# A change to a kernel

A Trainium2 kernel in raw Bass for eight cores. Each change is traced through the code before it is run; then its result is given, and at the end why.

## The inputs

From the reference program:

~~~python
kernel_name = 'mk_adaln_d1_jaxref_1024_3e96fd'
def setup_inputs(seed: int = 0):
    np.random.seed(seed)
    _w = jnp.asarray
    def _L0_attn_setup():
        import jax, jax.numpy as jnp
        import numpy as np
        B, N, DIM = (2, 2048, 1024)
        H = 16
        HD = DIM // H
        key = jax.random.key(seed)
        ks = jax.random.split(key, 4)
        x = jax.random.normal(ks[0], (B, N, DIM), dtype=jnp.float32)
        w_qkv = jax.random.normal(ks[1], (DIM, 3 * DIM), dtype=jnp.float32) / np.sqrt(DIM)
        w_proj = jax.random.normal(ks[2], (DIM, DIM), dtype=jnp.float32) / np.sqrt(DIM)
        b_proj = jax.random.normal(ks[3], (DIM,), dtype=jnp.float32) * 0.01
        return {'x': x, 'w_qkv': w_qkv, 'w_proj': w_proj, 'b_proj': b_proj}
    _L0_attn_in = _L0_attn_setup()
    def _L0_ffn_setup():
        import jax, jax.numpy as jnp
        import numpy as np
        BLOCK = 16
        _GRID = jnp.array([0.0, 0.5, 1.0, 1.5, 2.0, 3.0, 4.0, 6.0], dtype=jnp.float32)
        _MID = jnp.array([0.25, 0.75, 1.25, 1.75, 2.5, 3.5, 5.0], dtype=jnp.float32)
        def fp4_quant_dequant(x):
            shape = x.shape
            xb = x.reshape(shape[:-1] + (shape[-1] // BLOCK, BLOCK))
            scale = jnp.max(jnp.abs(xb), axis=-1, keepdims=True) / 6.0
            scale = jnp.maximum(scale, jnp.float32(1e-12))
            xn = xb / scale
            idx = jnp.searchsorted(_MID, jnp.abs(xn))
            q = _GRID[idx] * jnp.sign(xn) * scale
            return q.reshape(shape)
        def fp4_linear(x, w):
            xq = fp4_quant_dequant(x)
            wq = fp4_quant_dequant(w)
            return jnp.einsum('bsk,nk->bsn', xq, wq)
        key = jax.random.key(seed)
        k1, k2, k3, k4 = jax.random.split(key, 4)
        H, I = (1024, 2816)
        x = jax.random.normal(k1, (4, 4096, H), dtype=jnp.float32)
        w_gate = jax.random.normal(k2, (I, H), dtype=jnp.float32) * 0.02
        w_up = jax.random.normal(k3, (I, H), dtype=jnp.float32) * 0.02
        w_down = jax.random.normal(k4, (H, I), dtype=jnp.float32) * 0.02
        return {'x': x, 'w_gate': w_gate, 'w_up': w_up, 'w_down': w_down}
    _L0_ffn_in = _L0_ffn_setup()
    _L0_c = _w((lambda *s: np.random.randn(*s).astype(np.float32) * 0.05)(4, 1024))
    _L0_wmod = _w((lambda *s: np.random.randn(*s).astype(np.float32) * 0.05)(1024, 6 * 1024) * (1024 ** -0.5))
    _d = {
        "L0_attn_x": _L0_attn_in["x"],
        "L0_attn_w_qkv": _L0_attn_in["w_qkv"],
        "L0_attn_w_proj": _L0_attn_in["w_proj"],
        "L0_attn_b_proj": _L0_attn_in["b_proj"],
        "L0_ffn_w_gate": _L0_ffn_in["w_gate"],
        "L0_ffn_w_up": _L0_ffn_in["w_up"],
        "L0_ffn_w_down": _L0_ffn_in["w_down"],
        "L0_c": _L0_c,
        "L0_wmod": _L0_wmod,
    }
    _x0 = _d["L0_attn_x"]
    _d["L0_attn_x"] = jax.random.normal(jax.random.fold_in(jax.random.key(seed), 1), (4, 4096, 1024), dtype=_x0.dtype)
    del _x0
    return _d
~~~

## The kernel

This version passes the check below. Parts that the changes do not touch are left out, as marked.

~~~python
import contextlib
import numpy as np
import concourse.bass as bass
import concourse.mybir as mybir
from concourse.bass_utils import run_bass_kernel_spmd
F32 = mybir.dt.float32
BF16 = mybir.dt.bfloat16
I32 = mybir.dt.int32
ALU = mybir.AluOpType
AF = mybir.ActivationFunctionType
AX = mybir.AxisListType.X
P = 128
N, D, NH, FI = 4096, 1024, 16, 2816
SL = 512
T = N // 2
KC = D // P
NSL = N // SL
KT = N // P
FIC = FI // P
QS = 512
NQS = T // QS
TH = T // 2
NPP = NH // 2
NB = NPP * NQS
QN = 2048
NMP = 16
HG = [(0, 8), (8, 8), (16, 4), (20, 2)]
def build():
    nc = bass.Bass("TRN2", target_bir_lowering=False)
    x_in = nc.dram_tensor("x", [D, N], F32, kind="ExternalInput").ap()
    wqkv_in = nc.dram_tensor("wqkv", [D, 3 * D], F32, kind="ExternalInput").ap()
    wproj_in = nc.dram_tensor("wproj", [D, D], F32, kind="ExternalInput").ap()
    bproj_in = nc.dram_tensor("bproj", [P, KC], F32, kind="ExternalInput").ap()
    cvec_in = nc.dram_tensor("cvec", [P, D], F32, kind="ExternalInput").ap()
    wmod_in = nc.dram_tensor("wmod", [P, 6 * KC, D], F32, kind="ExternalInput").ap()
    wgate_in = nc.dram_tensor("wgate", [P, KC, FI], F32, kind="ExternalInput").ap()
    wup_in = nc.dram_tensor("wup", [P, KC, FI], F32, kind="ExternalInput").ap()
    wdown_in = nc.dram_tensor("wdown", [P, FIC, D], F32, kind="ExternalInput").ap()
    ident_in = nc.dram_tensor("ident", [P, P], F32, kind="ExternalInput").ap()
    ind_in = nc.dram_tensor("ind", [4, P], F32, kind="ExternalInput").ap()
    out_dram = nc.dram_tensor("out", [D, T], F32, kind="ExternalOutput").ap()
    vscr = nc.dram_tensor("vscr", [NPP, P, KT, 130], BF16, kind="Internal").ap()
    sscr = nc.dram_tensor("sscr", [2, 1024], F32, kind="Internal").ap()
    rscr = nc.dram_tensor("rscr", [2, 2, 1024], BF16, kind="Internal").ap()
    wq_dr = nc.dram_tensor("wq_dr", [33, P, QN], BF16, kind="Internal").ap()
# ... lines 46 to 48 left out
    vscr_k = vscr.rearrange("a p k m -> k p a m")
    es = contextlib.ExitStack()
    def sb(name, shape, dt, stack=None):
        return (stack or es).enter_context(nc.sbuf_tensor(name, shape, dt))
    def psum(name, parts, free, stack):
        banks = -(-free * 4 // 2048)
        return stack.enter_context(nc.psum_tensor(name, [parts, banks * 512], F32))
    def sem(name):
        return es.enter_context(nc.semaphore(name))
    def sems(name, n):
        return [sem(f"{name}{i}") for i in range(n)]
# ... lines 60 to 64 left out
    modc = sb("modc", [P, 6 * KC], F32)
# ... lines 66 to 85 left out
        wm = sb("wm", [P, 2 * KC, D], F32, mA)
# ... lines 87 to 100 left out
    with contextlib.ExitStack() as m1:
        wv_sb = sb("wv", [P, KC, D], BF16, m1)
        xb1 = sb("xbf", [P, KC, SL], BF16, m1)
        rstd1 = sb("rstdf", [P, SL], F32, m1)
        nmr1 = sb("nmrf", [P, SL], F32, m1)
        csil = sb("csil", [P, D], F32, m1)
        xs = [sb(f"xs{i}", [P, KC, SL], F32, m1) for i in range(3)]
        xsq1 = sb("xsqf", [P, KC, SL], BF16, m1)
        vst = [sb(f"vst{i}", [P, NH * 65], BF16, m1) for i in range(2)]
        scr1 = sb("scr1", [P, 2, D], F32, m1)
        mean1 = [psum(f"mean1_{i}", P, SL, m1) for i in range(2)]
        ex21 = [psum(f"ex21_{i}", P, SL, m1) for i in range(2)]
        v_ps = [psum(f"v_ps{i}", P, 512, m1) for i in range(2)]
        aux = [psum(f"aux{i}", P, 512, m1) for i in range(2)]
    with contextlib.ExitStack() as m3:
        O = sb("O", [P, KC, T], BF16, m3)
        vb = [sb(f"vb{i}", [P, KT, 130], BF16, m3) for i in range(2)]
        pbuf = [sb(f"pb{i}", [P, 1024], BF16, m3) for i in range(4)]
        wtile = [sb(f"wtile{i}", [P, QN], F32, m3) for i in range(2)]
        wqp = sb("wqp", [P, QN], F32, m3)
        wqr = sb("wqr", [P, QN], BF16, m3)
        wqs = [sb(f"wqs{i}", [P, 512], F32, m3) for i in range(2)]
        wout = [sb(f"wout{i}", [P, QN], BF16, m3) for i in range(2)]
        sst = [sb(f"sst{i}", [P, 1024], F32, m3) for i in range(2)]
        s_ps = [psum(f"s_ps{i}", P, 1024, m3) for i in range(2)]
        pv_ps = psum("pv_ps", 65, 1024, m3)
# ... lines 127 to 147 left out
    WP = ([(src[:, :, 256 * j:256 * (j + 1)], 8, 256, wq_dr[2 * j + u])
# ... lines 149 to 152 left out
             for m in range(2)])
    NWP = len(WP)
    WD0 = [22, 26, 30, 32]
    YB = [(2, 3, 2, 4) if b % 4 < 3 else (1, 2, 1, 7) for b in range(NB)]
    PIECE_BLOCK = [min((2 * NMP + 1 + 9 * (i + 1) - 1) // 11, NB - 1) for i in range(NWP)]
    s_bar = sem("s_bar")
    d_cc, d_bp, d_id, d_ind = sem("d_cc"), sem("d_bp"), sem("d_id"), sem("d_ind")
    d_wm = sems("d_wm", 4)
    d_x = sems("d_x", 3)
    d_wv = sem("d_wv")
    d_wqk = sems("d_wqk", 2)
    s_silu, s_mod, s_cast, s_xsq, s_stat, s_m2a, s_vara, s_rsa, s_ya, s_h = (
        sem(n) for n in ("s_silu", "s_mod", "s_cast", "s_xsq", "s_stat", "s_m2a", "s_vara", "s_rsa", "s_ya", "s_h"))
    s_one, s_v, s_vd, s_va_ = sem("s_one"), sem("s_v"), sem("s_vd"), sem("s_va_")
    d_vs = sems("d_vs", 2)
    s_prj, s_pev, s_sq, s_nrm, s_nmx = (sem(n) for n in ("s_prj", "s_pev", "s_sq", "s_nrm", "s_nmx"))
    s_kq, s_ktr, s_kp, s_kb, s_negc = (sem(n) for n in ("s_kq", "s_ktr", "s_kp", "s_kb", "s_negc"))
    d_v = sems("d_v", 2)
    s_S, s_E, s_PV, s_oev = (sem(n) for n in ("s_S", "s_E", "s_PV", "s_oev"))
    d_s1, d_s2, d_s3, d_s4 = sems("d_s1_", 2), sems("d_s2_", 2), sems("d_s3_", 2), sems("d_s4_", 2)
    s_rec, s_bc, s_on = sem("s_rec"), sem("s_bc"), sem("s_on")
# ... lines 174 to 177 left out
        sem(n) for n in ("s_xb", "s_st", "s_m2", "s_va", "s_rs2", "s_y", "s_h2", "s_h2q"))
# ... lines 179 to 181 left out
    def barrier(e, k):
        e.drain().then_inc(s_bar, 1)
        e.wait_ge(s_bar, 5 * k)
    def act_table(e, set_id):
        e.add_instruction(mybir.InstLoadActFuncSet(
            name=nc.get_next_instruction_name(), act_func_set_id=set_id, ins=[], outs=[]))
    TI = [(w, s) for s in range(4) for w in (1, 0)] + [(1, s) for s in range(4, NSL)]
    T0 = [2 * s if s < 4 else 4 + s for s in range(NSL)] + [12]
    NU = 2 * FIC
    HP = [(c0, n, m) for c0, n in HG for m in range(n // 2)]
    HP0 = [0, 4, 8, 10, 11]
    def prog_sync(e):
        e.dma_start(csil[:], cvec_in[:]).then_inc(d_cc, 16)
        e.dma_start(xs[0][:], xr[:, :, 0:SL]).then_inc(d_x[0], 16)
        for i in range(2):
            e.dma_start(wm[:, 4 * i:4 * (i + 1), :], wmod_in[:, 4 * i:4 * (i + 1), :]).then_inc(d_wm[i], 16)
        e.dma_start(ident[:], ident_in[:]).then_inc(d_id, 16)
        e.dma_start(bpcol[:], bproj_in[:]).then_inc(d_bp, 16)
        for s in range(1, 3):
            e.dma_start(xs[s][:], xr[:, :, SL * s:SL * (s + 1)]).then_inc(d_x[s], 16)
        def store_v(kt):
            e.wait_ge(s_vd, kt + 1)
            e.wait_ge(s_va_, kt + 1)
            e.dma_start(vscr_k[kt], vst[kt % 2][:].rearrange("p (a m) -> p a m", a=NPP)).then_inc(d_vs[kt % 2], 16)
        for s in range(NSL):
            if s + 3 < NSL:
                e.wait_ge(s_h, s + 1)
                e.dma_start(xs[s % 3][:], xr[:, :, SL * (s + 3):SL * (s + 4)]).then_inc(d_x[s % 3], 16)
            for kt in range(4 * s, 4 * s + 4):
                store_v(kt)
        for i in range(2):
            e.wait_ge(d_vs[i], 16 * (KT // 2))
        barrier(e, 1)
        def load_v(pp):
            e.dma_start(vb[pp % 2][:], vscr[pp]).then_inc(d_v[pp % 2], 16)
        def gather_sums(k):
            b = k % 2
            e.wait_ge(s_oev, k + 1)
            e.dma_start(sscr[b:b + 1, :], sst[b][64:65, :]).then_inc(d_s1[b], 16)
            e.wait_ge(d_s1[b], 16 * (k // 2 + 1))
            e.dma_start(rsum[b][:], sscr[b].rearrange("(p j) -> p j", j=8)).then_inc(d_s2[b], 16)
        def spread_rec(k):
            b = k % 2
            e.wait_ge(s_rec, k + 1)
            e.dma_start(rscr[b].rearrange("t (p j) -> p t j", j=8), rhl[b][:]).then_inc(d_s3[b], 16)
            e.wait_ge(d_s3[b], 16 * (k // 2 + 1))
            e.dma_start(rrow[b][:], rscr[b].rearrange("t (h n) -> (t h) n", h=2)).then_inc(d_s4[b], 16)
# ... lines 229 to 252 left out
        def load_gu(n):
            th, j = divmod(n, 11)
            if n >= 2:
                e.wait_ge(s_gu, NU * ((n - 2) // 11) + 4 * ((n - 2) % 11) + 4)
            e.dma_start(wgu[n % 2][:], wq_dr[2 * j:2 * j + 2].rearrange("u p n -> p u n")).then_inc(d_wg[n % 2], 16)
# ... lines 258 to 281 left out
    def prog_gpsimd(e):
        e.dma_start(ind4[:], ind_in[:]).then_inc(d_ind, 16)
        def load_wqk(pp):
            if pp >= 2:
                e.wait_ge(s_prj, 12 * (pp - 1))
            for u in range(2):
                e.dma_start(wqk[pp % 2][:, :, P * u:P * (u + 1)],
                            wqkv_r[:, :, D * u + P * pp:D * u + P * (pp + 1)]).then_inc(d_wqk[pp % 2], 16)
        for i in range(4):
            e.wait_ge(d_wm[i], 16)
        e.dma_start(wv_sb[:], wqkv_r[:, :, 2 * D:3 * D]).then_inc(d_wv, 16)
        load_wqk(0)
        load_wqk(1)
        barrier(e, 1)
        def load_piece(i):
            if i >= 2:
                e.wait_ge(s_pq, i - 1)
            if i < NMP:
                e.dma_start(wtile[i % 2][:].rearrange("p (r k) -> p r k", r=2),
                            wmod_in[:, 2 * KC + 2 * i:2 * KC + 2 * i + 2, :]).then_inc(d_pw[i % 2], 16)
            else:
                src, n, w, _ = WP[i - NMP]
                e.dma_start(wtile[i % 2][:, 0:n * w].rearrange("p (c n) -> p c n", c=n),
                            src).then_inc(d_pw[i % 2], 16)
        nxt = 0
        for pp in range(NPP):
            if pp + 2 < NPP:
                load_wqk(pp + 2)
            if pp == NPP - 1:
                e.wait_ge(s_S, KT * NQS * (NPP - 1))
                for kc in range(KC):
                    e.dma_start(wpj[kc], wproj_in[P * kc:P * (kc + 1), :]).then_inc(d_wpj, 16)
# ... lines 314 to 317 left out
        barrier(e, 3)
    def prog_scalar(e):
        act_table(e, 18)
        for i in range(2, 4):
            e.dma_start(wm[:, 4 * i:4 * (i + 1), :], wmod_in[:, 4 * i:4 * (i + 1), :]).then_inc(d_wm[i], 16)
        e.wait_ge(d_cc, 16)
        e.activation(csil[:], csil[:], AF.Silu).then_inc(s_silu, 1)
        act_table(e, 6)
        def squares(s):
            e.wait_ge(d_x[s % 3], 16 * (s // 3 + 1))
            if s >= 1:
                e.wait_ge(s_stat, s)
            e.activation(xsq1[:], xs[s % 3][:], AF.Square).then_inc(s_xsq, 1)
        def rstd_first(s):
            e.wait_ge(s_stat, s + 1)
            if s >= 1:
                e.wait_ge(s_ya, 4 * s)
            e.activation(rstd1[:], mean1[s % 2][:], AF.Square).then_inc(s_m2a, 1)
            e.wait_ge(s_vara, s + 1)
            e.activation(rstd1[:], rstd1[:], AF.Ln, bias=eps5[:], scale=1.0)
            e.drain()
            e.activation(rstd1[:], rstd1[:], AF.Exp, scale=-0.5).then_inc(s_rsa, 1)
        def affine(s, g):
            e.wait_ge(s_ya, 4 * s + g + 1)
            for c in (2 * g, 2 * g + 1):
                i = e.activation(h[:, c, SL * s:SL * (s + 1)], xs[s % 3][:, c, :], AF.Identity,
                                 bias=sa[:, c:c + 1], scale=ca1[:, c:c + 1])
            if g == 3:
                i.then_inc(s_h, 1)
        def evict_v(kt):
            e.wait_ge(s_v, 2 * kt + 2)
            if kt >= 2:
                e.wait_ge(d_vs[kt % 2], 16 * (kt // 2))
            e.copy(vst[kt % 2][:].rearrange("p (h m) -> p h m", m=65)[:, 8:16, 0:64],
                   v_ps[1][:].rearrange("p (h m) -> p h m", m=64)).then_inc(s_va_, 1)
        def bound(pp):
            e.wait_ge(s_kb, pp + 1)
            e.activation(nsq[:], aux[1][:, 256:257], AF.Ln, bias=eps30[:], scale=1.0)
            e.drain()
            e.activation(nsq[:], nsq[:], AF.Exp, scale=0.5)
            e.drain()
            e.activation(negc[pp % 2][:], nsq[:], AF.Identity, scale=-0.125).then_inc(s_negc, 1)
        squares(0)
        rstd_first(0)
        e.wait_ge(s_mod, 1)
        for g in range(4):
            affine(0, g)
        squares(1)
        e.wait_ge(s_one, 1)
        for s in range(NSL):
            nxt = s + 1 < NSL
# ... lines 369 to 384 left out
        for b in range(NB):
            pp, qs = divmod(b, NQS)
            for kt in range(KT):
                G = KT * b + kt
                e.wait_ge(s_S, G + 1)
                if G >= 4:
                    e.wait_ge(s_PV, G - 3)
                e.activation(pbuf[G % 4][:], s_ps[G % 2][:], AF.Exp,
                             bias=negc[pp % 2][:], scale=0.125).then_inc(s_E, 1)
                if qs == NQS - 1 and kt == 29 and pp + 1 < NPP:
                    bound(pp + 1)
        barrier(e, 2)
        def moments(jj):
            qs, oc = divmod(jj, KC)
            xs = x_own[:, oc, QS * qs:QS * (qs + 1)]
            e.wait_ge(s_pjev, jj + 1)
            if jj >= 2:
                e.wait_ge(s_st, jj - 1)
            e.copy(xb[jj % 2][:], xs)
            e.activation(xsq[jj % 2][:], xs, AF.Square).then_inc(s_xb, 1)
        def rstd_of(qs):
            b = qs % 2
            e.wait_ge(s_st, KC * (qs + 1))
            if qs >= 2:
                e.wait_ge(s_y, 2 * (qs - 1))
            e.activation(rstd[b][:], mean_ps[b][:], AF.Square).then_inc(s_m2, 1)
            e.wait_ge(s_va, qs + 1)
            e.activation(rstd[b][:], rstd[b][:], AF.Ln, bias=eps5[:], scale=1.0)
            e.drain()
            e.activation(rstd[b][:], rstd[b][:], AF.Exp, scale=-0.5).then_inc(s_rs2, 1)
        def modulate(k):
            y = (qt, qp)[k % 2][:].rearrange("p (c n) -> p c n", c=KC)
            e.wait_ge(s_y, k + 1)
            for c in range(KC):
                i = e.activation(h2q[:, c, 256 * k:256 * (k + 1)], y[:, c, :], AF.Identity,
                                 bias=sbm[:, c:c + 1], scale=cb1[:, c:c + 1])
            i.then_inc(s_h2, 1)
# ... lines 422 to 440 left out
    def prog_vector(e):
        def quant(x_ap, out_ap, n, w, t, p, r, s6, rc):
            t3, p3, r3 = (v.rearrange("p (c n) -> p c n", c=n) for v in (t, p, r))
            m, sh = s6[:, 0:w], rc[:, 0:w]
            e.tensor_reduce(m, x_ap.rearrange("p c n -> p n c"), AX, ALU.max, apply_absolute_value=True)
            e.drain()
            yield
            step = 1
            while step < 16 // n:
                e.stream_shuffle(sh, m, [q ^ step for q in range(32)])
                e.drain()
                e.tensor_tensor(m, m, sh, ALU.max)
                e.drain()
                step *= 2
            e.tensor_scalar(m, m, 1.0 / 6.0, 1e-12, ALU.mult, ALU.max)
            e.drain()
            yield
            e.reciprocal(sh, m)
            e.drain()
            yield
            e.tensor_tensor(t3, x_ap, sh[:, None, :].broadcast_to([P, n, w]), ALU.mult)
            e.drain()
            yield
            e.tensor_scalar(p.bitcast(I32), t.bitcast(I32), 0x7fffffff, None, ALU.bitwise_and)
            e.drain()
            yield
            e.tensor_scalar(p, p, 1.0001, 4194304.0, ALU.max, ALU.mult)
            e.drain()
            yield
            e.tensor_tensor(t, t, p, ALU.add)
            e.drain()
            yield
            e.tensor_tensor(r, t, p, ALU.subtract)
            e.drain()
            yield
            e.tensor_tensor(out_ap, r3, m[:, None, :].broadcast_to([P, n, w]), ALU.mult)
            e.drain()
            yield
# ... lines 479 to 483 left out
        e.drain()
        e.memset(ind2[0:64, 0:1], 1.0)
        e.memset(ind2[64:128, 1:2], 1.0)
        for b in range(2):
            i = e.memset(vst[b][:].rearrange("p (h m) -> p h m", m=65)[:, :, 64:65], 1.0)
        i.then_inc(s_one, 1)
        def cast(s):
            e.wait_ge(d_x[s % 3], 16 * (s // 3 + 1))
            if s >= 1:
                e.wait_ge(s_stat, s)
            e.tensor_copy(xb1[:], xs[s % 3][:]).then_inc(s_cast, 1)
        def variance(s):
            e.wait_ge(s_m2a, s + 1)
            e.tensor_tensor(rstd1[:], ex21[s % 2][:], rstd1[:], ALU.subtract).then_inc(s_vara, 1)
            e.wait_ge(s_rsa, s + 1)
            e.scalar_tensor_tensor(nmr1[:], mean1[s % 2][:], -1.0, rstd1[:], ALU.mult, ALU.mult)
            e.drain()
        def normalise1(s, g):
            y = xs[s % 3][:, 2 * g:2 * g + 2, :]
            if g == 0:
                e.wait_ge(s_xsq, s + 1)
            e.tensor_tensor(y, y, rstd1[:, None, :].broadcast_to([P, 2, SL]), ALU.mult)
            e.drain()
            e.tensor_tensor(y, y, nmr1[:, None, :].broadcast_to([P, 2, SL]), ALU.add).then_inc(s_ya, 1)
        def evict_v(kt):
            e.wait_ge(s_v, 2 * kt + 1)
            if kt >= 2:
                e.wait_ge(d_vs[kt % 2], 16 * (kt // 2))
            e.tensor_copy(vst[kt % 2][:].rearrange("p (h m) -> p h m", m=65)[:, 0:8, 0:64],
                          v_ps[0][:].rearrange("p (h m) -> p h m", m=64)).then_inc(s_vd, 1)
        def evict_tile(t):
            pp, i = divmod(t, 12)
            w, s = TI[i]
            dst = (qb, kb)[w][pp % 2][:, SL * s:SL * (s + 1)]
            e.wait_ge(s_prj, t + 1)
            e.tensor_copy(dst, aux[t % 2][:]).then_inc(s_pev, 1)
            e.drain()
            if t >= 2:
                e.wait_ge(s_nrm, t - 1)
            e.tensor_tensor(sq[t % 2][:], dst, dst, ALU.mult).then_inc(s_sq, 1)
        def norm_max(t):
            pp, i = divmod(t, 12)
            w, s = TI[i]
            col = s if w else 8 + s
            e.wait_ge(s_nrm, t + 1)
            e.tensor_reduce(nall[pp % 2][:, col:col + 1], aux[t % 2][:, 0:8], AX, ALU.max).then_inc(s_nmx, 1)
        def pair_max(pp):
            e.drain()
            e.tensor_reduce(kq[:, 0:1], nall[pp % 2][:, 0:8], AX, ALU.max)
            e.tensor_reduce(kq[:, 1:2], nall[pp % 2][:, 8:12], AX, ALU.max).then_inc(s_kq, 1)
        def pair_product(pp):
            e.wait_ge(s_ktr, pp + 1)
            e.tensor_reduce(smallf[0:1, 0:2], aux[1][0:1, 0:256].rearrange("o (a n) -> o a n", a=2), AX, ALU.max)
            e.drain()
            e.tensor_tensor(smallf[0:1, 2:3], smallf[0:1, 0:1], smallf[0:1, 1:2], ALU.mult).then_inc(s_kp, 1)
        cast(0)
        e.wait_ge(s_silu, 1)
        for r in range(0, 2 * KC, 2):
            if r % 4 == 0:
                e.wait_ge(d_wm[r // 4], 16)
            e.tensor_tensor(scr1[:], wm[:, r:r + 2, :], csil[:, None, :].broadcast_to([P, 2, D]), ALU.mult)
            e.drain()
            e.tensor_reduce(modc[:, r:r + 2], scr1[:], AX, ALU.add)
            e.drain()
        e.drain()
        e.tensor_scalar(ca1[:], modc[:, KC:2 * KC], 1.0, None, ALU.add).then_inc(s_mod, 1)
        variance(0)
        for g in range(4):
# ... lines 552 to 577 left out
        def side_work():
            for i in range(NMP):
                e.wait_ge(d_pw[i % 2], 16 * (i // 2 + 1))
                j = 2 * KC + 2 * i
                prod = wqp[:].rearrange("p (r k) -> p r k", r=2)
                e.tensor_tensor(prod, wtile[i % 2][:].rearrange("p (r k) -> p r k", r=2),
                                csil[:, None, :].broadcast_to([P, 2, D]), ALU.mult).then_inc(s_pq, 1)
                e.drain()
                yield
                e.tensor_reduce(modc[:, j:j + 2], prod, AX, ALU.add)
                e.drain()
                yield
            e.drain()
            e.tensor_scalar(cb1[:], modc[:, 4 * KC:5 * KC], 1.0, None, ALU.add)
            for lo, dst in ((2 * KC, gacol), (5 * KC, gbcol)):
                src, sg = modc[:, lo:lo + KC], smallf[:, 8:8 + KC]
                e.scalar_tensor_tensor(dst[:], src, -1.0, src, ALU.mult, ALU.max)
                e.tensor_scalar(sg, src, 0.0, 2.0, ALU.is_ge, ALU.mult)
                e.drain()
                e.tensor_scalar(sg, sg, -1.0, None, ALU.add)
                e.tensor_scalar(dst[:], dst[:], 0.25, None, ALU.max)
                e.drain()
                e.tensor_tensor(dst[:], dst[:], sg, ALU.mult)
                e.drain()
            e.wait_ge(d_bp, 16)
            e.tensor_tensor(gabp[:], gacol[:], bpcol[:], ALU.mult)
            yield
            for i in range(NWP):
                _, n, w, _ = WP[i]
                j = NMP + i
                e.wait_ge(d_pw[j % 2], 16 * (j // 2 + 1))
                if i >= 2:
                    e.wait_ge(d_pws[i % 2], 16 * (i // 2))
                x3, o3 = (v[:, 0:n * w].rearrange("p (c n) -> p c n", c=n) for v in (wtile[j % 2], wout[i % 2]))
                steps = quant(x3, o3, n, w, wtile[j % 2][:, 0:n * w], wqp[:, 0:n * w], wqr[:, 0:n * w],
                              wqs[0][:], wqs[1][:])
                for _ in range(8):
                    next(steps)
                    yield
                next(steps)
                e.memset(smallf[0:1, 16:17], 0.0).then_inc(s_pq, 1)
                e.memset(smallf[0:1, 17:18], 0.0).then_inc(s_pwq, 1)
                yield
        def evict_block(k):
            pp, qs = divmod(k, NQS)
            e.wait_ge(s_PV, KT * (k + 1))
            for hi in range(2):
                e.tensor_copy(O[64 * hi:64 * hi + 64, pp, QS * qs:QS * (qs + 1)],
                              pv_ps[0:64, 512 * hi:512 * (hi + 1)])
            e.tensor_copy(sst[k % 2][64:65, :], pv_ps[64:65, :]).then_inc(s_oev, 1)
        def reciprocals(k):
            b = k % 2
            e.wait_ge(d_s2[b], 16 * (k // 2 + 1))
            e.reciprocal(rf[:], rsum[b][:])
            e.drain()
            e.tensor_copy(rhl[b][:, 0, :], rf[:])
            e.drain()
            e.tensor_tensor(rhl[b][:, 1, :], rf[:], rhl[b][:, 0, :], ALU.subtract).then_inc(s_rec, 1)
        def scale_block(k):
            pp, qs = divmod(k, NQS)
            o = O[:, pp, QS * qs:QS * (qs + 1)]
            e.wait_ge(s_bc, k + 1)
            e.tensor_tensor(o, o, aux[k % 2][:], ALU.mult).then_inc(s_on, 1)
        side = side_work()
        for b in range(NB):
            pp, qs = divmod(b, NQS)
            t = 12 * (pp + 1) + 3 * qs
            tiles = pp + 1 < NPP
            if b >= 1:
                evict_block(b - 1)
            if tiles:
                evict_tile(t)
            for _ in range(YB[b][0]):
                next(side, None)
            if b >= 1:
                reciprocals(b - 1)
            if tiles:
                norm_max(t)
                evict_tile(t + 1)
            for _ in range(YB[b][1]):
                next(side, None)
            if tiles:
                evict_tile(t + 2)
                norm_max(t + 1)
            for _ in range(YB[b][2]):
                next(side, None)
            if b >= 1:
                scale_block(b - 1)
            if tiles:
                norm_max(t + 2)
                if qs == NQS - 1:
                    pair_max(pp + 1)
                    pair_product(pp + 1)
            if b >= NB - 3:
                e.wait_ge(d_xr, 16 * NQS)
                for c in range(3 * (b - NB + 3), min(3 * (b - NB + 3) + 3, KC)):
                    e.tensor_scalar(x_own[:, c, :], x_own[:, c, :], gabp[:, c:c + 1], None, ALU.add)
            for _ in range(YB[b][3]):
                next(side, None)
        for _ in side:
            pass
        evict_block(NB - 1)
        barrier(e, 2)
        def residual(jj):
            qs, oc = divmod(jj, KC)
            xs = x_own[:, oc, QS * qs:QS * (qs + 1)]
            e.wait_ge(s_pj, jj + 1)
            e.scalar_tensor_tensor(xs, pj_ps[jj % 2][:], gacol[:, oc:oc + 1], xs,
                                   ALU.mult, ALU.add).then_inc(s_pjev, 1)
        def spread(qs):
            b = qs % 2
            e.wait_ge(s_m2, qs + 1)
            e.tensor_tensor(rstd[b][:], ex2_ps[b][:], rstd[b][:], ALU.subtract).then_inc(s_va, 1)
            e.wait_ge(s_rs2, qs + 1)
            e.scalar_tensor_tensor(nmr[b][:], mean_ps[b][:], -1.0, rstd[b][:], ALU.mult, ALU.mult)
            e.drain()
        def normalise(k):
            b, lo = (k // 2) % 2, 256 * (k % 2)
            y = (qt, qp)[k % 2][:].rearrange("p (c n) -> p c n", c=KC)
            if k >= 2:
                e.wait_ge(s_h2, k - 1)
            e.tensor_tensor(y, x_own[:, :, 256 * k:256 * (k + 1)],
                            rstd[b][:, None, lo:lo + 256].broadcast_to([P, KC, 256]), ALU.mult)
            e.drain()
            e.tensor_tensor(y, y, nmr[b][:, None, lo:lo + 256].broadcast_to([P, KC, 256]),
                            ALU.add).then_inc(s_y, 1)
# ... lines 704 to 720 left out
        def quant_x(k):
            xs = h2q[:, :, 256 * k:256 * (k + 1)]
            yield from quant(xs, xs, KC, 256, qt[:], qp[:], qr[:], qs_[0][:], qs_[1][:])
            e.memset(smallf[0:1, 9:10], 0.0).then_inc(s_h2q, 1)
        def quant_h(k):
            c0, n, m = HP[k]
            w = QN // n
            hs = hq[:, c0:c0 + n, w * m:w * (m + 1)]
            yield from quant(hs, hs, n, w, qt[:], qp[:], qr[:], qs_[0][:], qs_[1][:])
            e.memset(smallf[0:1, 10:11], 0.0).then_inc(s_hq, 1)
        def multiply(n):
            th, u = divmod(n, NU)
            c, s = divmod(u, 2)
            e.wait_ge(s_si, n + 1)
            if th == 1 and u == 0:
                e.wait_ge(s_dn, KC)
            e.tensor_tensor(hq[:, c, QS * s:QS * (s + 1)], silu_sb[n % 2][:], u_ps[n % 2][:],
                            ALU.mult).then_inc(s_mu, 1)
        def down(m):
            th, oc = divmod(m, KC)
            e.wait_ge(s_dn, m + 1)
            for s in range(2):
                xs = x_own[:, oc, TH * th + QS * s:TH * th + QS * (s + 1)]
                e.scalar_tensor_tensor(xs, dn_ps[2 * (m % 2) + s][:], gbcol[:, oc:oc + 1], xs,
                                       ALU.mult, ALU.add).then_inc(s_res, 1)
        def chain(gens):
            for g in gens:
                yield from g
        for _ in chain([quant_x(k) for k in range(4)]):
# ... lines 750 to 765 left out
    def prog_tensor(e):
# ... lines 767 to 776 left out
        def value(kt, half):
            if kt >= 1:
                e.wait_ge((s_vd, s_va_)[half], kt)
            for kc in range(KC):
                i = e.matmul(v_ps[half][:], h[:, kc, P * kt:P * (kt + 1)], wv_sb[:, kc, 512 * half:512 * (half + 1)],
                             start=(kc == 0), stop=(kc == KC - 1))
            i.then_inc(s_v, 1)
        def project(t, lo, hi):
            pp, i = divmod(t, 12)
            w, s = TI[i]
            if lo == 0:
                e.wait_ge(d_wqk[pp % 2], 32 * (pp // 2 + 1))
                if t >= 2:
                    e.wait_ge(s_nmx, t - 1)
                if pp >= 1 and i == 1:
                    e.wait_ge(s_negc, pp)
            for kc in range(lo, hi):
                j = e.matmul(aux[t % 2][:], wqk[pp % 2][:, kc, P * w:P * (w + 1)], h[:, kc, SL * s:SL * (s + 1)],
                             start=(kc == 0), stop=(kc == KC - 1))
            if hi == KC:
                j.then_inc(s_prj, 1)
        def norm(t):
            e.wait_ge(s_sq, t + 1)
            for u in range(4):
                i = e.matmul(aux[t % 2][:, 2 * u:2 * u + 2], sq[t % 2][:, P * u:P * (u + 1)], ind2[:],
                             start=True, stop=True)
            i.then_inc(s_nrm, 1)
        def pair_rows(pp):
            e.wait_ge(s_kq, pp + 1)
            for u in range(2):
                i = e.matmul(aux[1][0:1, P * u:P * (u + 1)], kq[:, u:u + 1], ident[:], start=True, stop=True)
            i.then_inc(s_ktr, 1)
        def pair_spread(pp):
            e.wait_ge(s_kp, pp + 1)
            e.matmul(aux[1][:, 256:257], ones1x[:], smallf[0:1, 2:3], start=True, stop=True).then_inc(s_kb, 1)
# ... lines 812 to 830 left out
        def score(G):
            b, kt = divmod(G, KT)
            pp, qs = divmod(b, NQS)
            u = pp % 2
            if b % NQS == 0 and kt == 0:
                e.wait_ge(s_pev, 12 * (pp + 1))
            if G >= 2:
                e.wait_ge(s_E, G - 1)
            e.matmul(s_ps[G % 2][:, 0:512], kb[u][0:64, P * kt:P * (kt + 1)],
                     qb[u][0:64, QS * qs:QS * (qs + 1)], start=True, stop=True, tile_position=(0, 0))
            e.matmul(s_ps[G % 2][:, 512:1024], kb[u][64:128, P * kt:P * (kt + 1)],
                     qb[u][64:128, QS * qs:QS * (qs + 1)], start=True, stop=True,
                     tile_position=(64, 0)).then_inc(s_S, 1)
        def weigh(G):
            b, kt = divmod(G, KT)
            pp = b // NQS
            if kt == 0:
                if b % NQS == 0:
                    e.wait_ge(d_v[pp % 2], 16 * (pp // 2 + 1))
                if b >= 1:
                    e.wait_ge(s_oev, b)
            e.wait_ge(s_E, G + 1)
            e.matmul(pv_ps[:, 0:512], vb[pp % 2][:, kt, 0:65], pbuf[G % 4][:, 0:512],
                     start=(kt == 0), stop=(kt == KT - 1))
            e.matmul(pv_ps[:, 512:1024], vb[pp % 2][:, kt, 65:130], pbuf[G % 4][:, 512:1024],
                     start=(kt == 0), stop=(kt == KT - 1)).then_inc(s_PV, 1)
        def spread_block(k):
            e.wait_ge(d_s4[k % 2], 16 * (k // 2 + 1))
            if k >= 1:
                e.wait_ge(s_on, k - 1)
            if 3 * (k + 1) + 12 < 12 * NPP:
                e.wait_ge(s_nmx, 3 * (k + 1) + 14)
            else:
                e.wait_ge(s_negc, NPP)
            e.matmul(aux[k % 2][:], ind4[:], rrow[k % 2][:], start=True, stop=True).then_inc(s_bc, 1)
        e.wait_ge(d_ind, 16)
        for b in range(NB):
            pp, qs = divmod(b, NQS)
            last = qs == NQS - 1
            t = 12 * (pp + 1) + 3 * qs
            PB, PC = (((3, 3, 2), (3, 3, 2)) if last else ((2, 2, 2, 2), (2, 2, 2, 2)))
            for j in range(KT // 2):
                G = KT * b + 2 * j
                score(G)
                score(G + 1)
                if j == 1 and pp + 1 < NPP:
                    if b >= 2:
                        e.wait_ge(s_on, b - 1)
                    project(t, 0, KC)
                if G >= 2:
                    weigh(G - 2)
                    weigh(G - 1)
                if pp + 1 < NPP:
                    if 2 <= j < 2 + len(PB):
                        lo = sum(PB[:j - 2])
                        project(t + 1, lo, lo + PB[j - 2])
                    if j == 4:
                        norm(t)
                    jc = 2 + len(PB)
                    if jc <= j < jc + len(PC):
                        lo = sum(PC[:j - jc])
                        project(t + 2, lo, lo + PC[j - jc])
                    if j == (7 if last else 8):
                        norm(t + 1)
                    if j == (9 if last else 12):
                        norm(t + 2)
                if j == (10 if last else 11) and b >= 1:
                    spread_block(b - 1)
                if last and pp + 1 < NPP:
                    if j == 12:
                        pair_rows(pp + 1)
                    if j == 14:
                        pair_spread(pp + 1)
        weigh(KT * NB - 2)
        weigh(KT * NB - 1)
        barrier(e, 2)
        def out_project(jj):
            qs, oc = divmod(jj, KC)
            if oc == 0:
                e.wait_ge(s_on, NB - NQS + 1 + qs)
            if jj >= 2:
                e.wait_ge(s_pjev, jj - 1)
# ... lines 913 to 916 left out
        def moments(jj):
            qs, oc = divmod(jj, KC)
            b = qs % 2
            e.wait_ge(s_xb, jj + 1)
            if oc == 0 and qs >= 2:
                e.wait_ge(s_y, 2 * (qs - 1))
            e.matmul(mean_ps[b][:], mean128[:], xb[jj % 2][:], start=(oc == 0), stop=(oc == KC - 1))
            e.matmul(ex2_ps[b][:], mean128[:], xsq[jj % 2][:], start=(oc == 0),
                     stop=(oc == KC - 1)).then_inc(s_st, 1)
# ... lines 926 to 987 left out
_NC_CACHE = {}
def _get_nc():
    if "nc" not in _NC_CACHE:
        _NC_CACHE["nc"] = build()
    return _NC_CACHE["nc"]
def kernel(L0_attn_x, L0_attn_w_qkv, L0_attn_w_proj, L0_attn_b_proj,
# ... lines 994 to 1008 left out
    ind = np.tile(np.repeat(np.eye(2, dtype=np.float32), 64, axis=1), (2, 1))
# ... lines 1010 to 1013 left out
    for core in range(8):
# ... lines 1015 to 1028 left out
    for core in range(8):
# ... lines 1030 to 1034 left out
~~~

## The check

Each version is built for the chip and then run in the instruction-level simulator with its race detector on. The run must end, and the outputs must be finite and agree with the reference within bounds. A version can fail by a data race, a semaphore race, a deadlock, NaN or inf, wrong values, a read of memory that it has not written, or a refusal by the build. The simulator fills memory that was never written with NaN and refuses most reads of bytes that still belong to an earlier tile.

## Change 1, to the kernel above

~~~diff
--- before.py
+++ after.py
@@ -24,6 +24,7 @@
 NB = NPP * NQS
 QN = 2048
 NMP = 16
+NPB = 6
 HG = [(0, 8), (8, 8), (16, 4), (20, 2)]
 def build():
     nc = bass.Bass("TRN2", target_bir_lowering=False)
@@ -106,19 +107,20 @@
         csil = sb("csil", [P, D], F32, m1)
         xs = [sb(f"xs{i}", [P, KC, SL], F32, m1) for i in range(3)]
         xsq1 = sb("xsqf", [P, KC, SL], BF16, m1)
-        vst = [sb(f"vst{i}", [P, NH * 65], BF16, m1) for i in range(2)]
-        scr1 = sb("scr1", [P, 2, D], F32, m1)
+        vst = [sb(f"vst{i}", [P, NH * 65], BF16, m1) for i in range(4)]
+        scr1_t = sb("scr1", [P, 2, D], F32, m1)
         mean1 = [psum(f"mean1_{i}", P, SL, m1) for i in range(2)]
         ex21 = [psum(f"ex21_{i}", P, SL, m1) for i in range(2)]
         v_ps = [psum(f"v_ps{i}", P, 512, m1) for i in range(2)]
         aux = [psum(f"aux{i}", P, 512, m1) for i in range(2)]
+    scr1 = scr1_t[:]
+    scr2 = xb1[:].rearrange("p c n -> p (c n)").bitcast(F32).rearrange("p (r k) -> p r k", r=2)
     with contextlib.ExitStack() as m3:
         O = sb("O", [P, KC, T], BF16, m3)
         vb = [sb(f"vb{i}", [P, KT, 130], BF16, m3) for i in range(2)]
-        pbuf = [sb(f"pb{i}", [P, 1024], BF16, m3) for i in range(4)]
+        pbuf = [sb(f"pb{i}", [P, 1024], BF16, m3) for i in range(NPB)]
         wtile = [sb(f"wtile{i}", [P, QN], F32, m3) for i in range(2)]
         wqp = sb("wqp", [P, QN], F32, m3)
-        wqr = sb("wqr", [P, QN], BF16, m3)
         wqs = [sb(f"wqs{i}", [P, 512], F32, m3) for i in range(2)]
         wout = [sb(f"wout{i}", [P, QN], BF16, m3) for i in range(2)]
         sst = [sb(f"sst{i}", [P, 1024], F32, m3) for i in range(2)]
@@ -153,7 +155,7 @@
              for m in range(2)])
     NWP = len(WP)
     WD0 = [22, 26, 30, 32]
-    YB = [(2, 3, 2, 4) if b % 4 < 3 else (1, 2, 1, 7) for b in range(NB)]
+    YB = [(2, 3, 2, 4) if b % 4 < 3 else (2, 2, 1, 6) for b in range(NB)]
     PIECE_BLOCK = [min((2 * NMP + 1 + 9 * (i + 1) - 1) // 11, NB - 1) for i in range(NWP)]
     s_bar = sem("s_bar")
     d_cc, d_bp, d_id, d_ind = sem("d_cc"), sem("d_bp"), sem("d_id"), sem("d_ind")
@@ -164,7 +166,8 @@
     s_silu, s_mod, s_cast, s_xsq, s_stat, s_m2a, s_vara, s_rsa, s_ya, s_h = (
         sem(n) for n in ("s_silu", "s_mod", "s_cast", "s_xsq", "s_stat", "s_m2a", "s_vara", "s_rsa", "s_ya", "s_h"))
     s_one, s_v, s_vd, s_va_ = sem("s_one"), sem("s_v"), sem("s_vd"), sem("s_va_")
-    d_vs = sems("d_vs", 2)
+    d_vs = sems("d_vs", 4)
+    s_pr, s_red = sem("s_pr"), sem("s_red")
     s_prj, s_pev, s_sq, s_nrm, s_nmx = (sem(n) for n in ("s_prj", "s_pev", "s_sq", "s_nrm", "s_nmx"))
     s_kq, s_ktr, s_kp, s_kb, s_negc = (sem(n) for n in ("s_kq", "s_ktr", "s_kp", "s_kb", "s_negc"))
     d_v = sems("d_v", 2)
@@ -192,9 +195,9 @@
     HP0 = [0, 4, 8, 10, 11]
     def prog_sync(e):
         e.dma_start(csil[:], cvec_in[:]).then_inc(d_cc, 16)
+        for i in range(0, 4, 2):
+            e.dma_start(wm[:, 4 * i:4 * (i + 1), :], wmod_in[:, 4 * i:4 * (i + 1), :]).then_inc(d_wm[i], 16)
         e.dma_start(xs[0][:], xr[:, :, 0:SL]).then_inc(d_x[0], 16)
-        for i in range(2):
-            e.dma_start(wm[:, 4 * i:4 * (i + 1), :], wmod_in[:, 4 * i:4 * (i + 1), :]).then_inc(d_wm[i], 16)
         e.dma_start(ident[:], ident_in[:]).then_inc(d_id, 16)
         e.dma_start(bpcol[:], bproj_in[:]).then_inc(d_bp, 16)
         for s in range(1, 3):
@@ -202,15 +205,15 @@
         def store_v(kt):
             e.wait_ge(s_vd, kt + 1)
             e.wait_ge(s_va_, kt + 1)
-            e.dma_start(vscr_k[kt], vst[kt % 2][:].rearrange("p (a m) -> p a m", a=NPP)).then_inc(d_vs[kt % 2], 16)
+            e.dma_start(vscr_k[kt], vst[kt % 4][:].rearrange("p (a m) -> p a m", a=NPP)).then_inc(d_vs[kt % 4], 16)
         for s in range(NSL):
             if s + 3 < NSL:
                 e.wait_ge(s_h, s + 1)
                 e.dma_start(xs[s % 3][:], xr[:, :, SL * (s + 3):SL * (s + 4)]).then_inc(d_x[s % 3], 16)
             for kt in range(4 * s, 4 * s + 4):
                 store_v(kt)
-        for i in range(2):
-            e.wait_ge(d_vs[i], 16 * (KT // 2))
+        for i in range(4):
+            e.wait_ge(d_vs[i], 16 * (KT // 4))
         barrier(e, 1)
         def load_v(pp):
             e.dma_start(vb[pp % 2][:], vscr[pp]).then_inc(d_v[pp % 2], 16)
@@ -287,8 +290,7 @@
             for u in range(2):
                 e.dma_start(wqk[pp % 2][:, :, P * u:P * (u + 1)],
                             wqkv_r[:, :, D * u + P * pp:D * u + P * (pp + 1)]).then_inc(d_wqk[pp % 2], 16)
-        for i in range(4):
-            e.wait_ge(d_wm[i], 16)
+        e.wait_ge(d_x[0], 16)
         e.dma_start(wv_sb[:], wqkv_r[:, :, 2 * D:3 * D]).then_inc(d_wv, 16)
         load_wqk(0)
         load_wqk(1)
@@ -318,7 +320,7 @@
         barrier(e, 3)
     def prog_scalar(e):
         act_table(e, 18)
-        for i in range(2, 4):
+        for i in range(1, 4, 2):
             e.dma_start(wm[:, 4 * i:4 * (i + 1), :], wmod_in[:, 4 * i:4 * (i + 1), :]).then_inc(d_wm[i], 16)
         e.wait_ge(d_cc, 16)
         e.activation(csil[:], csil[:], AF.Silu).then_inc(s_silu, 1)
@@ -346,9 +348,9 @@
                 i.then_inc(s_h, 1)
         def evict_v(kt):
             e.wait_ge(s_v, 2 * kt + 2)
-            if kt >= 2:
-                e.wait_ge(d_vs[kt % 2], 16 * (kt // 2))
-            e.copy(vst[kt % 2][:].rearrange("p (h m) -> p h m", m=65)[:, 8:16, 0:64],
+            if kt >= 4:
+                e.wait_ge(d_vs[kt % 4], 16 * (kt // 4))
+            e.copy(vst[kt % 4][:].rearrange("p (h m) -> p h m", m=65)[:, 8:16, 0:64],
                    v_ps[1][:].rearrange("p (h m) -> p h m", m=64)).then_inc(s_va_, 1)
         def bound(pp):
             e.wait_ge(s_kb, pp + 1)
@@ -357,12 +359,17 @@
             e.activation(nsq[:], nsq[:], AF.Exp, scale=0.5)
             e.drain()
             e.activation(negc[pp % 2][:], nsq[:], AF.Identity, scale=-0.125).then_inc(s_negc, 1)
+        for i in range(KC):
+            e.wait_ge(s_pr, i + 1)
+            for r in range(2):
+                row = (scr1, scr2)[i % 2][:, r, :]
+                e.activation(row, row, AF.Copy, accum_out=modc[:, 2 * i + r:2 * i + r + 1]).then_inc(s_red, 1)
         squares(0)
         rstd_first(0)
+        squares(1)
         e.wait_ge(s_mod, 1)
         for g in range(4):
             affine(0, g)
-        squares(1)
         e.wait_ge(s_one, 1)
         for s in range(NSL):
             nxt = s + 1 < NSL
@@ -387,11 +394,11 @@
             for kt in range(KT):
                 G = KT * b + kt
                 e.wait_ge(s_S, G + 1)
-                if G >= 4:
-                    e.wait_ge(s_PV, G - 3)
-                e.activation(pbuf[G % 4][:], s_ps[G % 2][:], AF.Exp,
+                if G >= NPB:
+                    e.wait_ge(s_PV, G - NPB + 1)
+                e.activation(pbuf[G % NPB][:], s_ps[G % 2][:], AF.Exp,
                              bias=negc[pp % 2][:], scale=0.125).then_inc(s_E, 1)
-                if qs == NQS - 1 and kt == 29 and pp + 1 < NPP:
+                if qs == NQS - 1 and kt == 30 and pp + 1 < NPP:
                     bound(pp + 1)
         barrier(e, 2)
         def moments(jj):
@@ -484,7 +491,7 @@
         e.drain()
         e.memset(ind2[0:64, 0:1], 1.0)
         e.memset(ind2[64:128, 1:2], 1.0)
-        for b in range(2):
+        for b in range(4):
             i = e.memset(vst[b][:].rearrange("p (h m) -> p h m", m=65)[:, :, 64:65], 1.0)
         i.then_inc(s_one, 1)
         def cast(s):
@@ -507,9 +514,9 @@
             e.tensor_tensor(y, y, nmr1[:, None, :].broadcast_to([P, 2, SL]), ALU.add).then_inc(s_ya, 1)
         def evict_v(kt):
             e.wait_ge(s_v, 2 * kt + 1)
-            if kt >= 2:
-                e.wait_ge(d_vs[kt % 2], 16 * (kt // 2))
-            e.tensor_copy(vst[kt % 2][:].rearrange("p (h m) -> p h m", m=65)[:, 0:8, 0:64],
+            if kt >= 4:
+                e.wait_ge(d_vs[kt % 4], 16 * (kt // 4))
+            e.tensor_copy(vst[kt % 4][:].rearrange("p (h m) -> p h m", m=65)[:, 0:8, 0:64],
                           v_ps[0][:].rearrange("p (h m) -> p h m", m=64)).then_inc(s_vd, 1)
         def evict_tile(t):
             pp, i = divmod(t, 12)
@@ -536,16 +543,16 @@
             e.tensor_reduce(smallf[0:1, 0:2], aux[1][0:1, 0:256].rearrange("o (a n) -> o a n", a=2), AX, ALU.max)
             e.drain()
             e.tensor_tensor(smallf[0:1, 2:3], smallf[0:1, 0:1], smallf[0:1, 1:2], ALU.mult).then_inc(s_kp, 1)
+        e.wait_ge(s_silu, 1)
+        for i in range(KC):
+            if i % 2 == 0:
+                e.wait_ge(d_wm[i // 2], 16)
+            if i >= 2:
+                e.wait_ge(s_red, 2 * (i - 1))
+            e.tensor_tensor((scr1, scr2)[i % 2], wm[:, 2 * i:2 * i + 2, :],
+                            csil[:, None, :].broadcast_to([P, 2, D]), ALU.mult).then_inc(s_pr, 1)
+        e.wait_ge(s_red, 2 * KC)
         cast(0)
-        e.wait_ge(s_silu, 1)
-        for r in range(0, 2 * KC, 2):
-            if r % 4 == 0:
-                e.wait_ge(d_wm[r // 4], 16)
-            e.tensor_tensor(scr1[:], wm[:, r:r + 2, :], csil[:, None, :].broadcast_to([P, 2, D]), ALU.mult)
-            e.drain()
-            e.tensor_reduce(modc[:, r:r + 2], scr1[:], AX, ALU.add)
-            e.drain()
-        e.drain()
         e.tensor_scalar(ca1[:], modc[:, KC:2 * KC], 1.0, None, ALU.add).then_inc(s_mod, 1)
         variance(0)
         for g in range(4):
@@ -609,7 +616,7 @@
                 if i >= 2:
                     e.wait_ge(d_pws[i % 2], 16 * (i // 2))
                 x3, o3 = (v[:, 0:n * w].rearrange("p (c n) -> p c n", c=n) for v in (wtile[j % 2], wout[i % 2]))
-                steps = quant(x3, o3, n, w, wtile[j % 2][:, 0:n * w], wqp[:, 0:n * w], wqr[:, 0:n * w],
+                steps = quant(x3, o3, n, w, wtile[j % 2][:, 0:n * w], wqp[:, 0:n * w], wtile[j % 2][:, 0:n * w],
                               wqs[0][:], wqs[1][:])
                 for _ in range(8):
                     next(steps)
@@ -621,10 +628,7 @@
         def evict_block(k):
             pp, qs = divmod(k, NQS)
             e.wait_ge(s_PV, KT * (k + 1))
-            for hi in range(2):
-                e.tensor_copy(O[64 * hi:64 * hi + 64, pp, QS * qs:QS * (qs + 1)],
-                              pv_ps[0:64, 512 * hi:512 * (hi + 1)])
-            e.tensor_copy(sst[k % 2][64:65, :], pv_ps[64:65, :]).then_inc(s_oev, 1)
+            e.tensor_copy(sst[k % 2][0:65, :], pv_ps[:]).then_inc(s_oev, 1)
         def reciprocals(k):
             b = k % 2
             e.wait_ge(d_s2[b], 16 * (k // 2 + 1))
@@ -635,45 +639,55 @@
             e.tensor_tensor(rhl[b][:, 1, :], rf[:], rhl[b][:, 0, :], ALU.subtract).then_inc(s_rec, 1)
         def scale_block(k):
             pp, qs = divmod(k, NQS)
-            o = O[:, pp, QS * qs:QS * (qs + 1)]
             e.wait_ge(s_bc, k + 1)
-            e.tensor_tensor(o, o, aux[k % 2][:], ALU.mult).then_inc(s_on, 1)
+            for hi in range(2):
+                i = e.tensor_tensor(O[64 * hi:64 * hi + 64, pp, QS * qs:QS * (qs + 1)],
+                                    sst[k % 2][0:64, 512 * hi:512 * (hi + 1)],
+                                    aux[k % 2][64 * hi:64 * hi + 64, :], ALU.mult)
+            i.then_inc(s_on, 1)
+        def work(n):
+            for _ in range(n):
+                next(side, None)
         side = side_work()
         for b in range(NB):
             pp, qs = divmod(b, NQS)
+            last = qs == NQS - 1
             t = 12 * (pp + 1) + 3 * qs
             tiles = pp + 1 < NPP
             if b >= 1:
                 evict_block(b - 1)
+            if b >= 1 and (b - 1) // NQS + 1 < NPP and qs >= 1:
+                norm_max(t - 1)
             if tiles:
                 evict_tile(t)
-            for _ in range(YB[b][0]):
-                next(side, None)
+            work(YB[b][0])
             if b >= 1:
                 reciprocals(b - 1)
             if tiles:
                 norm_max(t)
                 evict_tile(t + 1)
-            for _ in range(YB[b][1]):
-                next(side, None)
-            if tiles:
+            work(YB[b][1])
+            if tiles and last:
                 evict_tile(t + 2)
                 norm_max(t + 1)
-            for _ in range(YB[b][2]):
-                next(side, None)
+                work(YB[b][2])
+                norm_max(t + 2)
+                pair_max(pp + 1)
+                pair_product(pp + 1)
+            elif tiles:
+                norm_max(t + 1)
+                work(YB[b][2])
+            else:
+                work(YB[b][2])
             if b >= 1:
                 scale_block(b - 1)
-            if tiles:
-                norm_max(t + 2)
-                if qs == NQS - 1:
-                    pair_max(pp + 1)
-                    pair_product(pp + 1)
+            if tiles and not last:
+                evict_tile(t + 2)
             if b >= NB - 3:
                 e.wait_ge(d_xr, 16 * NQS)
                 for c in range(3 * (b - NB + 3), min(3 * (b - NB + 3) + 3, KC)):
                     e.tensor_scalar(x_own[:, c, :], x_own[:, c, :], gabp[:, c:c + 1], None, ALU.add)
-            for _ in range(YB[b][3]):
-                next(side, None)
+            work(YB[b][3])
         for _ in side:
             pass
         evict_block(NB - 1)
@@ -850,9 +864,9 @@
                 if b >= 1:
                     e.wait_ge(s_oev, b)
             e.wait_ge(s_E, G + 1)
-            e.matmul(pv_ps[:, 0:512], vb[pp % 2][:, kt, 0:65], pbuf[G % 4][:, 0:512],
+            e.matmul(pv_ps[:, 0:512], vb[pp % 2][:, kt, 0:65], pbuf[G % NPB][:, 0:512],
                      start=(kt == 0), stop=(kt == KT - 1))
-            e.matmul(pv_ps[:, 512:1024], vb[pp % 2][:, kt, 65:130], pbuf[G % 4][:, 512:1024],
+            e.matmul(pv_ps[:, 512:1024], vb[pp % 2][:, kt, 65:130], pbuf[G % NPB][:, 512:1024],
                      start=(kt == 0), stop=(kt == KT - 1)).then_inc(s_PV, 1)
         def spread_block(k):
             e.wait_ge(d_s4[k % 2], 16 * (k // 2 + 1))
@@ -867,40 +881,48 @@
         for b in range(NB):
             pp, qs = divmod(b, NQS)
             last = qs == NQS - 1
+            tiles = pp + 1 < NPP
             t = 12 * (pp + 1) + 3 * qs
-            PB, PC = (((3, 3, 2), (3, 3, 2)) if last else ((2, 2, 2, 2), (2, 2, 2, 2)))
+            PB, PC = (((2, 2, 2, 2), (2, 2, 2, 2)) if last else ((1, 1, 2, 1, 1, 2), (1, 1, 2, 1, 1, 2)))
+            jc = 3 + len(PB)
             for j in range(KT // 2):
                 G = KT * b + 2 * j
                 score(G)
                 score(G + 1)
-                if j == 1 and pp + 1 < NPP:
+                if j == 0 and G >= 2:
+                    weigh(G - 2)
+                    weigh(G - 1)
+                    if tiles and qs >= 1:
+                        norm(t - 1)
+                if j == 1 and tiles:
                     if b >= 2:
                         e.wait_ge(s_on, b - 1)
                     project(t, 0, KC)
-                if G >= 2:
+                if j == 2:
+                    weigh(G - 4)
+                    weigh(G - 3)
+                if j >= 2:
                     weigh(G - 2)
                     weigh(G - 1)
-                if pp + 1 < NPP:
-                    if 2 <= j < 2 + len(PB):
-                        lo = sum(PB[:j - 2])
-                        project(t + 1, lo, lo + PB[j - 2])
+                if tiles:
                     if j == 4:
                         norm(t)
-                    jc = 2 + len(PB)
+                    if 3 <= j < jc:
+                        lo = sum(PB[:j - 3])
+                        project(t + 1, lo, lo + PB[j - 3])
                     if jc <= j < jc + len(PC):
                         lo = sum(PC[:j - jc])
                         project(t + 2, lo, lo + PC[j - jc])
-                    if j == (7 if last else 8):
+                    if j == (8 if last else 10):
                         norm(t + 1)
-                    if j == (9 if last else 12):
+                    if last and j == 12:
                         norm(t + 2)
-                if j == (10 if last else 11) and b >= 1:
+                    if last and j == 13:
+                        pair_rows(pp + 1)
+                    if last and j == 14:
+                        pair_spread(pp + 1)
+                if j == (15 if last else 13) and b >= 1:
                     spread_block(b - 1)
-                if last and pp + 1 < NPP:
-                    if j == 12:
-                        pair_rows(pp + 1)
-                    if j == 14:
-                        pair_spread(pp + 1)
         weigh(KT * NB - 2)
         weigh(KT * NB - 1)
         barrier(e, 2)
~~~

### Trace

1. Hunks, in order.
 - `NPB = 6`.
 - m1: `vst` goes from 2 to 4; `scr2` is an F32 view of `xb1`.
 - m3: `pbuf` goes from 4 to 6; `wqr` is removed.
 - `YB` for the last block of a pair becomes (2,2,1,6).
 - `d_vs` has four semaphores; `s_pr` and `s_red` are new.
 - `wm` loads are split by parity over sync and scalar; gpsimd waits on `d_x[0]`.
 - V stores and evictions go modulo 4.
 - ACT reduces modulation rows through `accum_out`; `squares(1)` is earlier.
 - The exp ring has NPB slots; `bound` moves from kt 29 to 30.
 - `quant` gets `wtile` as r.
 - `evict_block` copies 65 rows to `sst`; `scale_block` writes O.
 - DVE tile order and PE block schedule change.

2. Space. m1: wv 16384, xb1 8192, rstd1+nmr1 4096, csil 4096, xs 49152, xsq1 8192, vst 4*2080=8320, scr1 8192, in all 106624 bytes. Printed m3: O 32768, vb 16640, pbuf 12288, wtile 16384, wqp 8192, wqs 4096, wout 8192, sst 8192, in all 106752. The printed m3 total is unchanged (+4096, -4096), and m1 stays below it. csil is at bytes 28672 to 32768 of m1. On a shared base that is O's pair 7, first written by `scale_block(28)` in block 29, while the 16 modulation pieces end in about block 3.

3. Modulation. DVE writes scr at i=0 and 1; at i=2 it waits `s_red>=2`, both rows of i=0; at i=7 it waits 12, through i=5. ACT waits `s_pr>=i+1`. Does `cast(0)` overwrite `scr2` early? `e.wait_ge(s_red, 2 * KC)` stands before it and also orders modc before `ca1`. wm row pairs 0,1 use `d_wm[0]`, and so on to 6,7 with `d_wm[3]`. Copy is in every table set, as the Trainium skill's ScalarE page states, so set 6 serves.

4. Start of phase 1. `squares(1)` needs d_x[1], issued without a condition, and `s_stat>=1`, already met by `rstd_first(0)`. Gpsimd's `d_x[0]>=16` is met by the first load; the reload follows `s_h`. For vst, kt=4 waits `d_vs[0]>=16` and kt=31 waits `d_vs[3]>=112`, seven stores; the end waits 128, eight each. All four buffers get their ones columns before `s_one`.

5. Exp ring. Exp G waits `s_PV>=G-5`, which is weigh G-6, the same slot. PE at j=0 weighs the previous block's last two, at j=1 none, at j=2 kt 0 to 3, and then two per step; j=15 does 28 and 29. At j=2 score base+5 needs exp base+3 only; exp base+5 needs `s_PV>=base`, reached at j=0. For b=0, j=2 weighs 0 to 3. The final two close the run.

6. quant. r equals t: `e.tensor_tensor(r, t, p, ALU.subtract)` is elementwise in place, and `out_ap` then reads it after a drain. `s_pq` comes only after the ninth step, so gpsimd cannot reload early. Both `YB` rows still sum to 11, which `PIECE_BLOCK` assumes.

7. evict and scale. Is sst[k%2] overwritten while the gather DMA reads row 64? DVE passed `d_s2` in `reciprocals(k-2)`, and sync issued that DMA after `d_s1`. scale_block(k-2) precedes on DVE. The read of sst after evict has drains between, inside `reciprocals`. The second multiply reads SBUF at partition 0 and PSUM at 64: one SBUF input and one PSUM input, so the VectorE hang clause on two SBUF inputs does not apply.

8. aux, ordinary block, b=1: t=15, in aux[1]; t+1=16 in aux[0]; t+2=17 in aux[1]; spread_block(0) in aux[0].
 - project(15) waits `s_on>=b-1`, where b>=2, so that the aux it overwrites is already scaled; at b=1 nothing has been spread yet.
 - project(16) waits `s_nmx>=15`, that is norm_max(14), first in DVE's block 1 after evict.
 - spread waits `s_nmx>=3+14=17`, norm_max(16), which DVE does before scale_block(0).
 - evict_tile(17) follows scale; project(17) ends at j=14. norm(17) is at j=0 of block 2, after its sq.
 No cycle appears: evict_block(1) needs weighs issued at j=0, and the first weigh of block 2, at j=2, needs that eviction and its own exp.

9. Last block, b=3: t=21, 22, 23 in aux[1], aux[0], aux[1]. project(23) is at j=7 to 10, norm(22) at 8, norm(23) at 12. DVE does evict 23, max 22, max 23, pair_max; pair_rows at 13 waits `s_kq`, so aux[1] is free. pair_product gives `s_kp` for j=14. spread_block(2) at j=15 uses aux[0] after norm_max(22). ACT's bound reads aux[1] column 256; the next writer is tile i=1, which waits `s_negc`. For b>=28, spread(27) waits `s_negc>=8`, and later ones `s_on>=k-1`.

10. bound at kt 30. Exp 30 needs score 30, at j=15, after pair_spread at 14; ACT waits for nothing later. Is negc complete before the next pair's first exp reads it? Base B: that exp waits `s_S>=B+1`, score(B) waits `s_E>=B-1`, which is exp kt=30, issued before bound. With kt 29 that same increment came after negc; now no semaphore on this path covers it, and no drain follows. One 1024-element exp, kt=31, stands between. The Trainium skill's VectorE page reports an intervening operation clearing such staleness there, and ScalarE's page gives about 93 ns of overlap between neighbours. In time the read is therefore clear of the write; a detector that demands an explicit edge could still object. This remains open.

11. Tail. `scale_block(NB-1)` now reads sst[1] rows 0 to 63; where it stands, and what overlays sst after barrier 2, are in left-out lines, as is part of prog_sync. Its bytes are written by `evict_block(NB-1)` before the barrier's drain.

12. Weighing. The aux reuse, rings and counts close on printed waits. The riskiest new access is negc with one exp between; the intervening exp kt=31 is its only separation. The next is sst in the tail. Neither is shown to fail, so the forecast leans to a pass, with a data race as the main alternative.

Verdict before the run: it passes the check (chance of passing: 63 in 100).

### Result

The version failed with a data race.

~~~text
RaceCondition: Single-core race (core 0)
READ(negc1) without proper synchronization with prior op WRITE(negc1) which is Activation instruction #280, but this READ is only synchronized with Activation instructions through #279.
Prior Instruction I-1457 : ACT Activation out=[dt.float32@negc1_set:[[1, 128], [1, 1]]] in=[dt.float32@nsq_set:[[1, 128], [1, 1]], 0, -0.125, 0] func=ActivationFunctionType.Identity  update:S[s_negc]++1
Current Instruction I-1463 : ACT Activation out=[dt.bfloat16@pb2_set:[[1024, 128], [1, 1024]]] in=[dt.float32@s_ps0_set:[[1024, 128], [1, 1024]], dt.float32@negc1_set:[[1, 128], [1, 1]], 0.125, 0] func=ActivationFunctionType.Exp  update:S[s_E]++1
~~~

## Trying a fix

Step 10 found this. WRITE(negc1), Activation #280, is `bound(1)`'s last operation; the READ is exp G=128, into pb2, covered only through #279. The intervening exp supplies no edge. A wait on `s_negc` before each pair's first exp supplies it and keeps `bound` at kt 30.

~~~diff
--- before.py
+++ after.py
@@ -395,4 +395,6 @@
                 G = KT * b + kt
                 e.wait_ge(s_S, G + 1)
+                if qs == 0 and kt == 0:
+                    e.wait_ge(s_negc, pp + 1)
                 if G >= NPB:
                     e.wait_ge(s_PV, G - NPB + 1)
~~~

Pair pp's first exp now waits for `s_negc` to reach pp+1, the increment of `bound(pp)`. ACT issued it earlier, so no deadlock should follow; PE's wait for `NPP` counts implies that `bound(0)` runs in left-out lines. The remaining risk is a fault that this race hid, chiefly `scale_block(NB-1)` reading sst in the tail, whose position and overlay are not printed. The printed aux and ring counts close, so a pass is likelier. Chance of passing: 84 in 100.

The patched version passed the check.

The run confirms that the wait on `s_negc` closes the race and that no second fault shows in this check, the tail's sst reads included; it was not run on a chip. It cures the fault and keeps all of change 1. It gives up only a possible overlap of a pair's first exp with the `negc` write. An `e.drain()` at the end of `bound` is another place for the order; that form was not run. That `bound(0)` stands in left-out lines follows from the count of `s_negc`.

## Why change 1 failed

Program order on VectorE or ScalarE does not by itself make an earlier write visible to a later read on the same engine; the message applies this rule, and the Trainium skill's VectorE page reports it measured, including a ScalarE accumulator output read stale as `scale`. Before the change, exp 30's increment followed the negc write and vouched for it. Whether a chip would be harmed is unclear: exp 31 stands between, and the page's intervening operation was on VectorE.

The trace in hindsight. Step 10 derived the lost edge, "now no semaphore on this path covers it, and no drain follows", then left it open. Step 12 leaned to a pass on "the intervening exp kt=31 is its only separation". That rested on step 10's "In time the read is therefore clear of the write", which took a VectorE staleness measurement as an ordering for ScalarE, although the check runs a race detector, which wants a semaphore or drain. The code's own `e.drain()` between the activations of `bound` showed that adjacent ACT dependencies are ordered explicitly here.

Step 7 was right that drains inside `reciprocals` order the sst read after the evict; a second edge is also printed: the chain from `s_oev` through the gather to `d_s2`, on which `reciprocals` waits.

Step 8's "norm_max(14), first in DVE's block 1 after evict" gave the right order. Step 5's ring arithmetic recounts correctly.

The tail use of sst named in steps 11 and 12 is unchanged in the patched version, which passed, so it was not a fault in this check.

To carry over. When an instruction is moved past a semaphore increment on its own engine, recompute which increment still vouches for its write before the later same-engine read. An unrelated instruction in between is not an order for this race detector.
